# A change to a kernel

A Trainium2 kernel in raw Bass. Each change is traced through the code before it is run; then its result is given, and at the end why.

## The inputs

The reference program's inputs, by name, type and shape:

~~~text
x: float32 [8, 256, 256]
cond_64: float32 [8, 64]
fside_16xSxS_0: float32 [16, 256, 256]
mask_BxS_bk0: bool [8, 256]
L0_cond_wt: float32 [8, 256]
L0_cond_wg: float32 [8, 64]
L0_cond_w_gate: float32 [8, 256, 128]
L0_cond_w_up: float32 [8, 256, 128]
L0_cond_w_down: float32 [8, 128, 256]
L0_cond_sw_gate: float32 [256, 256]
L0_cond_sw_up: float32 [256, 256]
L0_cond_sw_down: float32 [256, 256]
L0_ffn_Wg: float32 [256, 8]
L0_ffn_bg: float32 [8]
L0_ffn_W1: float32 [8, 256, 512]
L0_ffn_b1: float32 [8, 512]
L0_ffn_W2: float32 [8, 512, 256]
L0_ffn_b2: float32 [8, 256]
L1_cond_g_in: float32 [256]
L1_cond_null_attn_bias: float32 [16]
L1_cond_Wq: float32 [256, 1024]
L1_cond_Wkv: float32 [256, 128]
L1_cond_Wo: float32 [1024, 256]
L1_cond_g_out: float32 [256]
L1_ffn_gate_w: float32 [16, 256]
L1_ffn_expert_bias: float32 [16]
L1_ffn_w1: float32 [16, 128, 256]
L1_ffn_b1: float32 [16, 128]
L1_ffn_w2: float32 [16, 256, 128]
L1_ffn_b2: float32 [16, 256]
L1_ffn_w3: float32 [16, 128, 256]
L1_ffn_b3: float32 [16, 128]
L1_ffn_sw1: float32 [256, 256]
L1_ffn_sb1: float32 [256]
L1_ffn_sw2: float32 [256, 256]
L1_ffn_sb2: float32 [256]
L1_ffn_sw3: float32 [256, 256]
L1_ffn_sb3: float32 [256]
~~~

## The kernel

This version passes the check below. Parts that the changes do not touch are left out, as marked.

~~~python
from contextlib import ExitStack
import concourse.bass as bass
from concourse import mybir
F32 = mybir.dt.float32
F16 = mybir.dt.float16
I32 = mybir.dt.int32
U32 = mybir.dt.uint32
U8 = mybir.dt.uint8
ALU = mybir.AluOpType
ACT = mybir.ActivationFunctionType
AX_X = mybir.AxisListType.X
P = 128
BATCH, SEQ, DIM = 8, 256, 256
# ... lines 14 to 16 left out
PAIRS = 2 * TOKENS
# ... lines 18 to 22 left out
HEADS, DH = 16, 64
# ... lines 24 to 33 left out
NPAIR = HEADS // 2
# ... lines 35 to 65 left out
class Ring:
    def __init__(self, sem, name, depth=RING, part_of=None):
        self.sems = part_of.sems[:depth] if part_of else [sem(f"{name}{r}") for r in range(depth)]
        self.count = part_of.count if part_of else [0] * depth
class RingOf(Ring):
    def __init__(self, *parts):
        self.sems = [s for ring, a, z in parts for s in ring.sems[a:z]]
        self.count = [n for ring, a, z in parts for n in ring.count[a:z]]
class Again(Ring):
    def __init__(self, *parts):
        self.sems, self.count = [s for s, n in parts], [n for s, n in parts]
class Use:
    def __init__(self, ring, tiles, dmas=1):
        self.sems, self.dmas = ring.sems, dmas
        self.before = list(ring.count)
        depth = len(ring.sems)
        for r in range(depth):
            ring.count[r] += 16 * dmas * len(range(r, tiles, depth))
        self.after = list(ring.count)
# ... lines 85 to 143 left out
class Attention:
    def __init__(self, sem, loads):
# ... lines 146 to 174 left out
        self.blocks_stored = None
        self.blocks_loaded = None
# ... lines 177 to 183 left out
def build(nc, io):
    ctx = ExitStack()
    with ctx:
# ... lines 187 to 213 left out
        c_wo = c_wo.rearrange("p (j n) -> p j n", j=NPAIR)
# ... lines 215 to 352 left out
        ffn_y = [b[:, 0:DIM] for b in (psY, psM)]
        rows_x = psX[:, :].rearrange("p (k i n) -> p k i n", k=KD, i=QT)
        keys_values_x = psX[:, 0:SEQ]
        values_x = psX[:, SEQ:SEQ + QT * DH].rearrange("p (i n) -> p i n", i=QT)
        y0_dram = nc.dram_tensor("y0_scratch", [TOKENS, DIM], F32, kind="Internal").ap()
        d_in = nc.dram_tensor("d_rows", [16 * TOKENS, ZROW], F32, kind="Internal").ap()
        blocks_dram = nc.dram_tensor("c_blocks", [4, 4, P, PIECE], F32, kind="Internal").ap()
        def by_tile(dram):
            return dram.rearrange("(t p) d -> t p d", p=P)
        def dram_tile(dram, t):
            return by_tile(dram)[bass.ds(t, 1), :, :].rearrange("o p d -> (o p) d")
        consts_made = sem("consts_made")
        first_loaded = sem("first_loaded")
        consts_loaded = sem("consts_loaded")
        x_loaded = sem("x_loaded")
        logitsT_done, logitsT_ready = sem("logitsT_done"), sem("logitsT_ready")
        def done_dmas(use, s0, off):
            each, depth = 16 * use.dmas, len(use.sems)
            return (each // depth) * s0 + each * (off // depth + 1) + use.before[off % depth]
        def wait_dma(eng, use, s0, off):
            eng.wait_ge(use.sems[off % len(use.sems)], done_dmas(use, s0, off))
        def wait_slot_free(eng, use, s0, off):
            wait(eng, use.sems[off % RING], done_dmas(use, s0, off) - 16 * use.dmas)
        def wait_dmas(eng, use):
            for s, n in zip(use.sems, use.after):
                eng.wait_ge(s, n)
        slots_stored, results_moved, tokens_stored = (Ring(sem, n) for n in ("slots_stored", "results_moved", "tokens_stored"))
        rows_gathered_deep = Ring(sem, "rows_gathered", ROWS_DEEP)
        rows_gathered = Ring(sem, "rows_gathered", ROWS, part_of=rows_gathered_deep)
        w1_loaded = Ring(sem, "w1_loaded")
        x_chunk = Use(slots_stored, RING)
        def slot_rows(f, off):
            ring = d_rows if f.name == "df" else rows
            return ring[:, off % len(f.loaded.sems), 0:DIM]
        def rows_landed(f, s0, off):
            return f.loaded.sems[off % len(f.loaded.sems)], done_dmas(f.loaded, s0, off)
        def stage(name, experts, src, loads, eps):
            s = Stage(sem, name, experts, src, 16 * loads, eps)
            s.pair_dram = nc.dram_tensor(f"{name}_pairs", [PAIRS + s.NT * P, DIM], F32, kind="Internal").ap() if name != "a" else None
            s.slot_dram = nc.dram_tensor(f"{name}_slots", [s.NT * P, DIM], F32, kind="Internal").ap() if name == "a" else None
            s.slots_stored = {"a": lambda: Use(slots_stored, (s.NT + 1) // PAIR), "b": lambda: Use(results_moved, s.NT), "d": lambda: None}[name]()
            s.gathered = Use(results_moved, TT, dmas=2) if name == "a" else None
            s.all_routed = 3 if name == "b" else 2
            s.experts = (s.routed, 1) if name == "d" else (s.experts_known, 4)
            s.token_stored = Use(tokens_stored, TT) if name == "b" else None
            return s
        def ffn(name, n, hw, hk, kind, st, w_in, w_out, b_in, b_out):
            f = Ffn(sem, name, n, hw, hk, kind, st, w_in, w_out, b_in, b_out)
            f.loaded = Use(rows_gathered_deep if kind == "leaky" else rows_gathered, n) if kind != "silu" else None
            f.outs = n if kind == "gelu" else (n + 1) // PAIR
            f.h_read = f.h_pre if kind == "gelu" else f.h_ready
            return f
        A = stage("a", 8, io["x"], 4, 1e-20)
        B = stage("b", 8, y0_dram, 3, 1e-9)
        D = stage("d", 16, None, 20, 1e-10)
        fA = ffn("af", A.NT, 256, 1, "leaky", st=A,
                 w_in=lambda j, k, t: a_wr[:, t % (DEEP * PAIR), k * 2 * P + j * P:k * 2 * P + (j + 1) * P],
                 w_out=lambda j, e: one(a_down, e), b_in=None, b_out=None)
        fB = ffn("bf", B.NT, 512, 4, "gelu", st=B,
                 w_in=lambda j, k, r: b_w1[:, r, (k * 4 + j) * P:(k * 4 + j + 1) * P],
                 w_out=lambda j, e: b_w2[:, bass.ds(e, 1), j, :].rearrange("p o n -> p (o n)"),
                 b_in=lambda e: one(b_b1, e).unsqueeze(2).to_broadcast([P, 4, P]), b_out=lambda e: one(b_b2, e))
        fD = ffn("df", D.NT, 256, 1, "silu", st=D,
                 w_in=lambda j, k, t: d_wr[:, t % (DEEP * PAIR), k * 2 * P + j * P:k * 2 * P + (j + 1) * P],
                 w_out=lambda j, e: one(d_w2, e), b_in=lambda j, e: d_b13[:, j, bass.ds(e, 1)], b_out=lambda e: one(d_b2, e))
        a_xT = a_xT.rearrange("p (k t) -> p k t", k=KD)
        def a_x_of(k, q):
            return a_xT[:, k, q * QUAD * P:(q + 1) * QUAD * P]
        def d_x_of(k, q):
            both = acc[:, QUAD * q:QUAD * q + QUAD, :].rearrange("p t n -> p (t n)")
            return both.rearrange("p (b k n) -> p b k n", b=QUAD // QT, k=KD)[:, :, k, :]
        A.rt, B.rt = rt_a, rt_b
        A.shared = Shared(sem, "as", A.tokT_ready, QUAD, a_x_of, a_hT.rearrange("p (r c t) -> p r c t", r=2, c=CHUNKS),
                          a_parts.rearrange("p (r n t) -> p r n t", r=KEPT, n=2), a_sgu, a_sdown, None)
        B.shared = None
        D.shared = Shared(sem, "ds", D.tokT_ready, QUAD // QT, d_x_of, None, d_parts, d_s13, d_s2, d_sb13)
        B.token_ready, D.token_ready = A.combined, sem("d_token_ready")
        D.dispatched = Use(RingOf((rows_gathered_deep, ROWS, ROWS_DEEP)), 4 * BATCH)
        A.ffn, B.ffn, D.ffn = fA, fB, fD
        fA.tiles, fD.tiles = (lambda f: lambda p: range(PAIR * p, min(PAIR * p + PAIR, f.n)))(fA), (lambda f: lambda p: range(PAIR * p, min(PAIR * p + PAIR, f.n)))(fD)
# ... lines 433 to 438 stand in the diff
        class Experts:
            def __init__(self, eng, f, depth=RING):
                self.eng, self.f, self.depth = eng, f, depth
                self.registers = [eng.alloc_register(f"{f.name}_expert{r}") for r in range(depth)]
            def fetch(self, s0, o):
                if live(s0, o, self.f.n):
                    self.eng.reg_load(self.registers[o % self.depth], tile_expert[0:1, bass.ds(s0 + o, 1)])
            def of(self, o):
                return self.eng.snap(self.registers[o % self.depth], min_val=0, max_val=self.f.st.E - 1)
        def logits_of(st, a, z):
            bank, at = (psL, 0) if a < HALF else (psM, HALF)
            return bank[:, (a - at) * st.E:(z - at) * st.E]
        def pe_turn_tokens(pe, st, rows, t, banks, u):
            wait(pe, st.tokT_ready, t - len(banks) + 1)
            for k in range(KD):
                last = pe.transpose(banks[u % len(banks)][:, k, :], rows[:, k * P:(k + 1) * P], ident[:, :])
            last.then_inc(st.tok_turned, 1)
        def pe_warm(pe):
            pe.wait_ge(consts_made, 2)
            for _ in range(8):
                pe.matmul(psM[:, 0:P], ones_f[:, :], ones_f[:, :], start=True, stop=True)
        def pe_cond_logits(pe):
            pe.wait_ge(cond_step, 1)
            pe.matmul(psM[:, 0:64], ones_f[0:64, :], cg[:, :, :].rearrange("p b e -> p (b e)"), start=True, stop=True
                      ).then_inc(cond_step, 1)
        def pe_router_quads(pe, st, w):
            def turn_back(q):
                pe.wait_ge(logitsT_ready, q + 1)
                for t in range(QUAD * q, QUAD * q + QUAD):
                    at = (t % QUAD) * P
                    pe.transpose(logits_of(st, t, t + 1), logitsT[0:st.E, q % 2, at:at + P], ident[0:st.E, 0:st.E]
                                 ).then_inc(st.logits_done, 1)
            def direct(q):
                for t in range(QUAD * q, QUAD * q + QUAD):
                    pe.wait_ge(st.tokT_ready, t + 1)
                    for k in range(KD):
                        last = pe.matmul(logits_of(st, t, t + 1), a_xT[:, k, t * P:(t + 1) * P], w[:, k, :],
                                         start=(k == 0), stop=(k == KD - 1))
                    last.then_inc(st.logits_done, 1)
            quads = TT // QUAD
            for q in range(quads + 1):
                if q < quads:
                    pe.wait_ge(x_chunk.sems[q], 16)
                for t in range(QUAD * q, min(QUAD * q + QUAD, TT)):
                    pe_turn_tokens(pe, st, acc[:, t, :], t, quad_x, t)
                if q == 1:
                    pe.wait_ge(first_loaded, 16 * len(first))
                    pe_cond_logits(pe)
                if 1 <= q < quads:
                    pe.wait_ge(st.tokT_ready, QUAD * q)
                    for k in range(KD):
                        last = pe.matmul(psH[0:st.E, (q - 1) % 2, :], w[:, k, :],
                                         st.shared.x_of(k, q - 1), start=(k == 0), stop=(k == KD - 1))
                    last.then_inc(logitsT_done, 1)
                if q == quads:
                    pe.wait_ge(cond_step, 3)
                if q >= 2:
                    turn_back(q - 2)
                if q == quads:
                    direct(q - 1)
        def pe_router_turn(pe, st, t):
            pe.wait_ge(st.token_ready, t + 1)
            pe_turn_tokens(pe, st, xr[:, t % RING, :], t, router_x, t)
        def pe_router_logits(pe, st, w, t):
            pe.wait_ge(st.tokT_ready, t + 1)
            for k in range(KD):
                last = pe.matmul(logits_of(st, t, t + 1), xrT[:, t % 2, k, :], w[:, k, :],
                                 start=(k == 0), stop=(k == KD - 1))
            last.then_inc(st.logits_done, 1)
        def pe_keep_clock(pe, n):
            for _ in range(n):
                pe.transpose(psY[:, 0:P], ident[:, :], ident[:, :])
        def pe_counts(pe, st):
            n = TT * st.E
            pe.wait_ge(st.onehot_ready, 2)
            oh_et = oh16[:, 0:n].rearrange("p (t e) -> p e t", e=st.E)
            pe.matmul(psM[:, 0:n], before16[:, :], oh_et, start=True, stop=True)
            pe.matmul(psM[:, n:2 * n], ones16[:, :], oh_et, start=True, stop=True).then_inc(st.prefix_done, 1)
        def pe_expert_row(pe, st):
            pe.wait_ge(st.experts_known, 2)
# ... lines 519 to 650 left out
        def act_shared_rest_d(act, sh):
            act.wait_ge(D.routed, D.all_routed)
            act.wait_ge(sh.h_ready, UNITS)
            wait_dmas(act, D.slots_stored)
# ... lines 655 to 849 left out
        def ask_w1(eng, experts, f, s0, o):
            experts.fetch(s0, o)
            e = experts.of(o)
            eng.dma_start(b_w1[:, o % RING, :], io["b_w1"][bass.ds(e, 1), :, :].rearrange("o p n -> (o p) n")
                          ).then_inc(f.w1.sems[o % RING], 16)
# ... lines 855 to 882 left out
        def dve_ffn_b(dve, f):
            experts = Experts(dve, f)
            def body(s0, u):
# ... lines 886 to 892 left out
                if live(s0, u - 2, f.n):
# ... lines 894 to 896 left out
                    wait_slot_free(dve, f.st.slots_stored, s0, u - 2)
# ... lines 898 to 901 left out
        def dve_ffn_pairs(dve, f):
# ... lines 903 to 918 left out
            def results(p):
                n, stored = len(f.tiles(p)), f.st.slots_stored
# ... lines 921 to 1128 left out
                if st is B and t >= ROWS:
                    pool.wait_ge(f.turned, t - ROWS + 1)
                elif st is A and t >= ROWS_DEEP:
                    pool.wait_ge(f.turned, (t - ROWS_DEEP) // PAIR + 1)
                landed, _ = rows_landed(f, 0, t)
                pool.indirect_dma_start(out=slot_rows(f, t), out_offset=None, in_=st.src,
                                        in_offset=bass.IndirectOffsetOnAxis(ap=inv[:, t:t + 1], axis=0)).then_inc(landed, 16)
        def pool_scatter_rows(pool, st, t):
            if t == 0:
                pool.wait_ge(st.routed, 2)
            pool.wait_ge(st.ffn.y_out, t + 1)
            pool.indirect_dma_start(out=st.pair_dram, out_offset=bass.IndirectOffsetOnAxis(ap=home[:, t:t + 1], axis=0),
                                    in_=ys[:, t % RING, :], in_offset=None).then_inc(st.slots_stored.sems[t % RING], 16)
        def pool_scatter_results(pool, st):
            f = st.ffn
            for t in range(st.NT):
                if t % PAIR == 0:
                    pool.wait_ge(f.y_out, t // PAIR + 1)
                    pool.wait_ge(st.homed, 2 * (t // PAIR) + 2)
                pool.indirect_dma_start(out=st.pair_dram, out_offset=bass.IndirectOffsetOnAxis(ap=home[:, t:t + 1], axis=0),
                                        in_=d_ys[:, t % ROWS, :], in_offset=None).then_inc(st.slots_stored.sems[t % ROWS], 16)
        def sp_load_rows(sp, st):
            f = st.ffn
            sp.wait_ge(*st.experts)
            wait_dmas(sp, st.dispatched)
            at = [sp.alloc_register(f"{f.name}_start{r}") for r in range(RING)]
            for t in range(f.n):
                if t >= ROWS:
                    p = (t - ROWS) // PAIR
                    sp.wait_ge(f.turned, p + 1)
                    sp.wait_ge(st.homed, 2 * p + 2)
                sp.reg_load(at[t % RING], tile_start[0:1, t:t + 1])
                row = sp.snap(at[t % RING], min_val=0, max_val=16 * TOKENS - P)
                sp.dma_start(d_rows[:, t % ROWS, :], d_in[bass.ds(row, P), :]).then_inc(f.loaded.sems[t % ROWS], 16)
        def load_results(eng, st, tiles):
            for t in tiles:
                if t < TT - SUMMED:
                    eng.dma_start(pair_rows_d[:, t, :, :], pair_rows(st, t)).then_inc(st.gathered.sems[t], 16)
                else:
                    own = t - (TT - SUMMED)
                    eng.dma_start(sum_rows[:, own, :, :], pair_rows(st, t)).then_inc(st.summed.sems[own], 16)
        def sp_combine(sp, st):
            wait_dmas(sp, st.slots_stored)
            load_results(sp, st, range(0, TT - SUMMED))
            for t in range(TT):
                sp.wait_ge(st.combined, t + 1)
                sp.dma_start(dram_tile(io["out"], t), x2[:, t, :]).then_inc(out_stored.sems[t % RING], 16)
            wait_dmas(sp, out_stored)
        def pool_slots(pool, st, between=None):
            behind = ROWS + 3
            for t in range(ROWS, st.NT + behind):
                if t >= behind:
                    pool_scatter_rows(pool, st, t - behind)
                if t < st.NT:
                    pool_gather_rows(pool, st, t, t + 1)
                if between is not None:
                    between(pool, t)
        def pool_gather_results(pool, st):
            pool.wait_ge(st.routed, st.all_routed)
            wait_dmas(pool, st.slots_stored)
            for t in range(TT):
                if t >= RING:
                    pool.wait_ge(st.combined, t - RING + 1)
                for c in range(2):
                    pool.indirect_dma_start(out=gat[:, t % RING, c, :], out_offset=None, in_=st.slot_dram,
                                            in_offset=bass.IndirectOffsetOnAxis(ap=slot_u[:, c * TT + t:c * TT + t + 1], axis=0)
                                            ).then_inc(st.gathered.sems[t % RING], 16)
        def pair_rows(st, t):
            pairs = st.pair_dram[0:PAIRS, :].rearrange("(t p c) d -> t p c d" if st is D else "(c t p) d -> t p c d", c=2, p=P)
            return pairs[bass.ds(t, 1), :, :, :].rearrange("o p c d -> (o p) c d")
        def sp_store_slots(sp, st):
            f, tiles = st.ffn, by_tile(st.slot_dram).rearrange("t p d -> p t d")
            for p in range(f.outs):
                n, at = len(f.tiles(p)), PAIR * (p % 2)
                sp.wait_ge(f.y_out, p + 1)
                sp.dma_start(tiles[:, PAIR * p:PAIR * p + n, :], ys[:, at:at + n, :]).then_inc(st.slots_stored.sems[p % RING], 16)
        def sp_store_tokens(sp, st, store):
            def body(s0, u):
                sp.wait_ge(st.combined, s0 + u + 1)
                store(s0, u)
# ... lines 1209 to 1217 stand in the diff
                last = pe.matmul(psM[:, 0:DIM], nv2[:, 0:1].to_broadcast([P, P]), c_wo[:, j, :], start=(j == 0), stop=(j == NPAIR - 1))
            last.then_inc(C.null_mm, 1)
        def pe_queries(pe, k, j, odd, b):
            if j == 0:
                pe.wait_ge(C.xnT_ready, 2 * b + 2)
            wait(pe, C.qr_ready, k if k < 2 else k - k % 2)
            for c in range(KD):
                last = pe.matmul(psY[:, (k % 2) * SEQ:(k % 2 + 1) * SEQ], c_wq[:, c, j * P:(j + 1) * P], c_xnT[:, odd, c, :],
                                 start=(c == 0), stop=(c == KD - 1))
            last.then_inc(C.qr_mm, 1)
        def pe_scores(pe, p, j, b):
            pe.wait_ge(C.qr_ready, p + 1)
            if j == 0:
                pe.wait_ge(C.kvT_ready, 3 * b + 2)
            wait(pe, C.score_ready, 2 * (p - 1))
            for i, (a, z) in enumerate(((0, KEYS0), (KEYS0, KEYS))):
                for o in range(2):
                    half = slice(DH * o, DH * o + DH)
                    last = pe.matmul(psS[j % 2][:, o, a:z], c_qr[half, j % 2, i * P:(i + 1) * P], c_kT[half, i:i + z - a],
                                     start=True, stop=True)
            last.then_inc(C.s_mm, 1)
        def pe_sum(pe, p, j, b):
            wait_dma(pe, C.blocks_loaded, 0, p)
            if j == 0:
                pe.wait_ge(C.v_ready, b + 1)
            wait(pe, C.o_ready, p - p % 2)
            sums = psL[:, :].rearrange("p (i r a q) -> p i r a q", i=QT, r=2, q=32)[:, :, p % 2, :, :]
            weights = c_x2[p % 4][:, :, 0:2 * (QT + 1), :].rearrange("p a (o i) q -> p o i a q", o=2)
            for n, queries, blocks in ((0, slice(0, QT), slice(0, QT)), (1, slice(1, QT), slice(QT, QT + 1))):
                for o in range(2):
                    last = pe.matmul(sums[DH * o:DH * o + DH, queries, :, :],
                                     c_v[:, b % 2, n, :], weights[:, o, blocks, :, :], start=(n == 0), stop=(n == 1))
            last.then_inc(C.pv_mm, 1)
        def pe_out(pe, p, j, b):
            pe.wait_ge(C.o_ready, p + 1)
            if j == 0:
                wait(pe, C.out_raw, 2 * b)
            for i in range(QT):
                last = pe.matmul(psM[:, i * DIM:(i + 1) * DIM], c_oT[:, i, p % 2, :], c_wo[:, j, :],
                                 start=(j == 0 and i == 0), stop=(j == NPAIR - 1), skip_group_check=True)
            last.then_inc(C.wo_mm, 1)
        def pe_rows(pe, b):
            pe.wait_ge(C.xn_ready, 2 * b + 2)
            wait(pe, C.v_ready, b)
            if b >= 3:
                pe.wait_ge(D.tokT_ready, b - 2)
            for i in range(QT):
                for k in range(KD):
                    last = pe.transpose(rows_x[:, k, i, :], c_xn[:, i, k * P:(k + 1) * P], ident[:, :])
            last.then_inc(C.xn_turned, 1)
        def pe_kv(pe, b, odd):
            pe.wait_ge(C.xnT_ready, 2 * b + 2)
            for k in range(KD):
                last = pe.matmul(keys_values_x, c_wkv[:, k, :], c_xnT[:, odd, k, :],
                                 start=(k == 0), stop=(k == KD - 1))
            last.then_inc(C.kv_mm, 1)
        def pe_v_turn(pe, b):
            pe.wait_ge(C.kvT_ready, 3 * b + 3)
            for i in range(QT):
                last = pe.transpose(values_x[:, i, :], c_vT[DH:P, i * P:(i + 1) * P], ident[DH:P, DH:P])
            last.then_inc(C.v_turned, 1)
        def pe_z_turn(pe, b):
            if b == BATCH - 1:
                pe.wait_ge(D.psx_read, 2 * b - 1)
            elif b == BATCH - 2:
                pe.wait_ge(D.tokT_ready, b)
            else:
                pe.wait_ge(C.v_ready, b + 3)
            pe.wait_ge(D.token_ready, 4 * b + 2)
            for i in range(QT):
                for k in range(KD):
                    last = pe.transpose(rows_x[:, k, i, :], d_stage[:, b % 2, 0, i, k * P:(k + 1) * P], ident[:, :])
            last.then_inc(D.tok_turned, 1)
        def pe_z_logits(pe, b, bank):
            pe.wait_ge(D.tokT_ready, b + 1)
            zT = acc[:, QT * b:QT * b + QT, :].rearrange("p i n -> p (i n)").rearrange("p (k i n) -> p k i n", k=KD, i=QT)
            for i in range(QT):
                for k in range(KD):
                    last = pe.matmul(bank[:, 16 * i:16 * i + 16], zT[:, k, i, :], d_gw[:, k, :], start=(k == 0), stop=(k == KD - 1))
            last.then_inc(D.logits_done, 1)
# ... lines 1298 to 1340 left out
        def pe_batch(pe, b, odd, first, last):
            pairs = NPAIR * BATCH
            for k in range(NPAIR // 2):
                a = NPAIR * b + 2 * k
                x = a - LAG
                for p in (a + 2, a + 3):
                    if p < pairs:
                        pe_scores(pe, p, p % NPAIR, p // NPAIR)
                for s in (x, x + 1):
                    if s >= 0:
                        pe_sum(pe, s, s % NPAIR, s // NPAIR)
# ... lines 1352 to 1359 left out
                for p in (a + 4, a + 5):
                    if p < pairs:
                        pe_queries(pe, p, p % NPAIR, p // NPAIR % 2, p // NPAIR)
                if k == 2 and last:
                    pe.wait_ge(D.weights_loaded, D.loads)
                    pe.wait_ge(C.qr_ready, pairs)
# ... lines 1366 to 1368 left out
                for s in (x, x + 1):
                    if s >= 0:
                        pe_out(pe, s, s % NPAIR, s // NPAIR)
# ... lines 1372 to 1386 left out
        def pe_attention(pe):
# ... lines 1388 to 1399 left out
            first = NPAIR * (BATCH - 1)
            for j in range(NPAIR - LAG, NPAIR, 2):
                for i in (j, j + 1):
                    pe_sum(pe, first + i, i, BATCH - 1)
                if j == NPAIR - LAG:
# ... lines 1405 to 1455 left out
        def act_load_d(act, p):
            n = p - NPAIR - 12
# ... lines 1458 to 1481 left out
        def act_batch(act, b, odd, first, last):
            for j in range(NPAIR):
                p = 8 * b + j
                more = not (last and j == NPAIR - 1)
                if first and j == 5:
                    act_rowsT(act, b + 1, 1 - odd)
                if j % 2 == 0 and p + 2 < NPAIR * BATCH:
# ... lines 1489 to 1530 left out
        def dve_first_batch(dve):
            for i, landed in enumerate((first_pair.sems[0], C.pairs_loaded)):
                row = x2[:, i, :]
                dve.wait_ge(landed, first_pair.after[0] if i == 0 else 16)
# ... lines 1535 to 1574 left out
        def dve_blocks(dve, p, j, o):
            n = ORDER.index(o)
            dve.wait_ge(C.p_ready, 4 * p + 2 * n + 2)
            if p >= 4 and n == 0:
                wait_dma(dve, C.blocks_stored, 0, p - 4)
            nc.vector.transpose(out=c_x1[p % 4][:, :, (QT + 1) * o:(QT + 1) * (o + 1), :].rearrange("p b i q -> p i b q"),
                                in_=c_p[:, j % 2, o, 1:1 + BLOCK].rearrange("p (i b q) -> p i b q", b=4, q=32)).then_inc(C.blocks_turned, 1)
        def dve_o(dve, p):
            dve.wait_ge(C.pv_mm, p + 2)
            wait_dma(dve, C.blocks_loaded, 0, p)
            wait_dma(dve, C.blocks_loaded, 0, p + 1)
# ... lines 1586 to 1747 left out
        def dve_batch(dve, b, odd, first, last):
            for j in range(NPAIR):
                p = 8 * b + j
                more = not (last and j == NPAIR - 1)
# ... lines 1752 to 1777 left out
        def dve_attention(dve):
# ... lines 1779 to 1795 left out
            for j in range(NPAIR - LAG - 2, NPAIR, 2):
                dve_o(dve, NPAIR * (BATCH - 1) + j)
# ... lines 1798 to 1881 left out
        def pool_dispatch(pool, b, n):
# ... lines 1883 to 1888 left out
            pool.indirect_dma_start(out=d_in, out_offset=bass.IndirectOffsetOnAxis(ap=t_dest[:, b % 2, n:n + 1], axis=0),
                                    in_=d_stage[:, b % 2, c, i, :], in_offset=None).then_inc(D.dispatched.sems[n], 16)
        def pool_batch(pool, b, odd, first, last):
            for j in range(NPAIR):
                p = 8 * b + j
                over = (j + 2) // NPAIR
                for n, o in enumerate(ORDER):
                    early = j == 6 and b + 2 < BATCH
                    h = 2 * j + n - 12 if early else 2 * j + n if first else 2 * j + n + 2
                    due = early or (h <= 2 * QT and not last)
                    if due:
                        pool_pairs_wait(pool, b + 2 if early else b + 1, h)
                    if j == 4 and n == 0:
                        pool.wait_ge(C.xn_ready, 2 * b + 2)
                    if not (last and over):
                        pool_bm(pool, b + over, p + 2, (j + 2) % NPAIR, o)
                    if due:
                        pool_pairs(pool, b + 2 if early else b + 1, h)
                    if (j, n) == ((3, 0) if first else (2, 1)) and not last:
                        pool_row_rstd(pool, b + 1)
                    if j == 4 and n == 0:
                        pool_add_bias(pool, b)
                    if j in (4, 5) and b >= 3:
                        pool_dispatch(pool, b - 3, 2 * (j - 4) + n)
                    if j == 6 and n == 1 and last:
                        pool_stage_free(pool, b - 1, 0)
                        pool_stage_free(pool, b - 1, 1)
                        for m in range(2 * QT):
                            pool_dispatch(pool, b - 2, m)
                    if (j, n) == ((7, 0) if last else (6, 1)) and not first:
                        pool_out_rstd(pool, b - 1)
                    if j == 7 and n == 1 and not first:
                        pool.wait_ge(C.z_step, 2 * b)
                        pool_z(pool, b - 1)
                        pool_z_again(pool, b - 1)
        def pool_biases(pool, t):
            n = t - RING - 20
            if n == 0:
                pool.wait_ge(C.loaded, C.loads)
            if n in (0, 1):
                a = (0, KEYS - 1)[n]
                pool.tensor_copy(c_bias[:, :, a:a + 1].rearrange("p h o -> p (h o)"), nullb[:, :]).then_inc(C.bias_ready, 1)
            elif n in (2, 4):
                a = (1, KEYS0 + P)[(n - 2) // 2]
                own = c_bias[:, :, a:a + P].rearrange("p h (b k) -> p h b k", b=4)
                pool.affine_select(out=own, in_=own, compare_op=ALU.is_ge, fill=-HIDDEN_KEY, base=0,
                                   pattern=[[0, HEADS], [-1, 4], [-4, 32]], channel_multiplier=1).then_inc(C.bias_ready, 1)
            elif n == 6:
                pool.memset(stage_flat, 0.0).then_inc(C.bias_ready, 1)
        def pool_attention(pool):
            for mask in c_mp:
                for a in (0, KEYS - 1):
                    pool.memset(mask[:, a:a + 1], 0.0).then_inc(C.bias_ready, 1)
            pool.wait_ge(C.bias_ready, 9)
            for p in range(2):
                for o in ORDER:
                    pool_bm(pool, 0, p, p, o)
            pool_row_rstd(pool, 0)
            batches(pool, pool_batch)
            pool_out_rstd(pool, BATCH - 1)
            pool.wait_ge(C.z_step, 2 * BATCH)
            pool_z(pool, BATCH - 1)
            pool_z_again(pool, BATCH - 1)
            for b in (BATCH - 2, BATCH - 1):
                for n in range(2 * QT):
                    pool_dispatch(pool, b, n)
        def sp_first_pairs(sp):
            for landed, i in ((first_pair.sems[0], 0), (C.pairs_loaded, 1)):
                sp.dma_start(c_gat[:, i, :, :], pair_rows(B, i)).then_inc(landed, 16)
        def sp_pairs(sp, b):
            wait(sp, B.combined, 2 * b)
            for i in range(QT):
                sp.dma_start(c_gat[:, i, :, :], pair_rows(B, 2 * b + i)).then_inc(C.pairs_loaded, 16)
        def sp_clear_rows(sp):
            sp.wait_ge(C.bias_ready, 5)
            first_rows = d_in.rearrange("(e s) n -> e s n", e=16)[:, 0:P, :].rearrange("e p n -> p e n")
            sp.dma_start(first_rows, stage_zero.unsqueeze(1).to_broadcast([P, 16, ZROW])).then_inc(D.zeroed, 16)
        def sp_store_blocks(sp, p):
            r = p % 4
            sp.wait_ge(C.blocks_turned, 3 * p + 3)
# ... lines 1969 to 1975 stand in the diff
            wait(sp, C.o_ready, p - 3)
            if p >= 2:
                wait_dma(sp, C.blocks_loaded, 0, p - 2)
            sp.dma_start(c_x2[p % 4].rearrange("p a n q -> p a (n q)"), blocks_dram[r].rearrange("a s m -> s a m")
                         ).then_inc(C.blocks_loaded.sems[p % 2], 16)
        def sp_attention(sp):
            sp_clear_rows(sp)
            wait_dmas(sp, B.slots_stored)
            sp_first_pairs(sp)
            sp_pairs(sp, 1)
# ... lines 1986 to 1998 stand in the diff
            load_broadcast(sp, d_b2, "d_b2", D.weights_loaded)
        def weighted(st, c, u, t, dst, base):
            return nc.vector.scalar_tensor_tensor(out=dst, in0=gat[:, u, c, :], scalar=gates[:, c, t:t + 1], in1=base,
                                                  op0=ALU.mult, op1=ALU.add)
        block = ctx.enter_context(nc.Block())
        out_stored = Use(tokens_stored, TT)
        first = [(a_wt, "a_wt"), (condT, "condT"), (a_wgT, "a_wgT")]
        small = [(b_wg, "b_wg"), (d_gw, "d_gw"), (g_in, "g_in"),
                 (nv2, "nv2"), (nk2, "nk2")]
        spread = [(b_bg, "b_bg"), (d_eb, "d_eb"), (g_out, "g_out"), (d_sb2, "d_sb2"), (nvb, "nvb"), (nullb, "nullb"), (mask8, "mask")]
        again = Again((A.weights_loaded, A.loads), (B.weights_loaded, B.loads), (C.loaded, C.loads), (first_loaded, 16 * len(first)),
                      (consts_loaded, 16 * (len(small) + len(spread))), (x_loaded, 16), (D.zeroed, 16), (C.pairs_loaded, 16 * (TT - 1)))
        D.gathered = Use(RingOf((rows_loaded, 0, ROWS), (again, 0, 2)), TT - SUMMED)
        D.summed = Use(RingOf((again, 2, 2 + SUMMED)), SUMMED)
        def load_all(eng, pairs, s):
            for dst, name in pairs:
                eng.dma_start(dst[:], io[name]).then_inc(s, 16)
        @block.sync
        def _(sp):
            x_tiles = io["x"].rearrange("(t p) d -> p t d", p=P)
            for q in range(TT // QUAD):
                sp.dma_start(acc[:, q * QUAD:(q + 1) * QUAD, :], x_tiles[:, q * QUAD:(q + 1) * QUAD, :]
                             ).then_inc(x_chunk.sems[q], 16)
            for dst, name in ((a_sgu, "a_sgu"), (a_sdown, "a_sdown"), (a_gu, "a_gu"), (a_down, "a_down")):
                sp.dma_start(dst, io[name]).then_inc(A.weights_loaded, 16)
            load_all(sp, small, consts_loaded)
            for dst, name in spread:
                load_broadcast(sp, dst[:], name, consts_loaded)
            sp.dma_start(b_w2, io["b_w2"]).then_inc(B.weights_loaded, 16)
            sp.dma_start(b_b1, io["b_b1"]).then_inc(B.weights_loaded, 16)
            load_broadcast(sp, b_b2, "b_b2", B.weights_loaded)
            def store_y0(s0, u):
                sp.dma_start(dram_tile(y0_dram, s0 + u), xr[:, u, :]).then_inc(B.token_stored.sems[u], 16)
            sp_store_slots(sp, A)
            sp_store_tokens(sp, A, store_y0)
            sp_first_w1(sp, fB)
            sp.wait_ge(fB.turned, RING)
            sp.dma_start(x2[:, :, :], x_tiles).then_inc(x_loaded, 16)
            for n, (dst, name) in enumerate(((c_wq, "c_wq"), (c_wkv, "c_wkv"), (c_wo, "c_wo"))):
                sp.wait_ge(fB.turned, 2 * RING + 2 * n)
                sp.dma_start(dst, io[name]).then_inc(C.loaded, 16)
            bias = io["fside"].rearrange("h (i p) j -> i p h j", p=P)
            sp.dma_start(c_bias[:, :, 1:KEYS0], bias[0, :, :, 0:P]).then_inc(C.loaded, 16)
            sp.wait_ge(fB.turned, 4 * RING)
            sp.dma_start(c_bias[:, :, KEYS0:KEYS - 1], bias[1]).then_inc(C.loaded, 16)
            sp_attention(sp)
            sp_load_rows(sp, D)
            sp_combine(sp, D)
        @block.scalar
        def _(act):
            load_all(act, first, first_loaded)
            act_router_quads(act, A)
            act_route(act, A)
            act_shared_keep(act, A.shared, 0)
            act_experts(act, A)
            act_shared_keep(act, A.shared, 1)
            act_expert_row(act, A)
            act_rows(act, A)
            act_shared_keep(act, A.shared, 2)
            act_ffn_pairs(act, fA)
            act_shared_rest_a(act, A.shared)
            act_route(act, B)
            act_experts(act, B)
            act_expert_row(act, B)
            act_rows(act, B)
            nc.scalar.activation(a_wgT[:, :], a_wgT[:, :], ACT.Gelu)
            act_ffn_b(act, fB)
            act_attention(act)
            act_dispatch_end(act)
            act_ffn_pairs(act, fD)
            act_shared_rest_d(act, D.shared)
        n_consts = 16 * (len(small) + len(spread))
        cond_step = sem("cond_step")
        @block.gpsimd
        def _(pool):
            pool.memset(ident[:, :], 0.0).then_inc(consts_made, 1)
            pool.memset(ones_f[:, :], 1.0).then_inc(consts_made, 1)
            pool.memset(minus_half[:, :], -0.5).then_inc(consts_made, 1)
            pool.memset(ones16[:, :], 1.0).then_inc(consts_made, 1)
            pool.memset(not_first[:, :, :], 1.0).then_inc(consts_made, 1)
# ... lines 2079 to 2266 left out
~~~

## The check

Each version is built for the chip and then run in the instruction-level simulator with its race detector on. The run must end, and the outputs must be finite and agree with the reference within bounds. A version can fail by a data race, a semaphore race, a deadlock, NaN or inf, wrong values, a read of memory that it has not written, or a refusal by the build. The simulator fills memory that was never written with NaN and refuses most reads of bytes that still belong to an earlier tile. The race detector takes semaphore waits and drains, with what follows from them, as order. Queue order serves between TensorE's matmuls and transposes, except in the row-tile case below; on another engine it does not order a compute instruction's write after an earlier compute instruction's read, whatever the distance. It also counts as data races, when nothing orders them, two engines on one PSUM bank and 32-partition quadrant, reads included; two matmuls from different row tiles of one tiling mode into one bank and quadrant; and two Pool instructions in which different Q7 cores both read or both write the same 16 partitions, the cores being counted from each operand's start partition. A wait on an engine's compute instruction covers its earlier compute instructions. Most reads of SBUF or PSUM bytes last written under another tensor's name are refused, padding included.

## Change 1, to the kernel above

~~~diff
--- before.py
+++ after.py
@@ -433,6 +433,7 @@
         fA.w_ring, fA.w_of = a_wr, lambda e: a_gu[:, bass.ds(e, 1), :, :].rearrange("p o k n -> p (o k n)")
         fD.w_ring, fD.w_of = d_wr, lambda e: d_w13[:, bass.ds(e, 1), :, :].rearrange("p o k n -> p (o k n)")
         fB.w1 = Use(w1_loaded, fB.n)
+        blocks_stored = Use(slots_stored, NPAIR * BATCH)
         rows_loaded = RingOf((w1_loaded, 0, RING), (slots_stored, 0, RING))
         fD.loaded = Use(rows_loaded, fD.n)
         D.slots_stored = Use(rows_gathered, fD.n)
@@ -1209,9 +1210,9 @@
             steps(sp, TT, body, 0, 0)
         C = Attention(sem, 16 * 5)
         first_pair = Use(tokens_stored, 1)
-        C.blocks_stored = Use(RingOf((tokens_stored, 0, 2)), NPAIR * BATCH)
+        C.blocks_stored = blocks_stored
         C.blocks_loaded = Use(RingOf((tokens_stored, 2, 4)), NPAIR * BATCH)
-        tokens_stored.count = C.blocks_stored.after + C.blocks_loaded.after
+        tokens_stored.count = tokens_stored.count[0:2] + C.blocks_loaded.after
         def pe_null(pe):
             pe.wait_ge(C.kT_fixed, 2)
             for j in range(NPAIR):
@@ -1969,7 +1970,7 @@
             if p >= 4:
                 wait_dma(sp, C.blocks_loaded, 0, p - 4)
             sp.dma_start(blocks_dram[r].rearrange("a (k b) m -> (a k) (b m)", b=4), c_x1[p % 4].rearrange("p b n q -> p (b n q)")
-                         ).then_inc(C.blocks_stored.sems[p % 2], 16)
+                         ).then_inc(C.blocks_stored.sems[p % 4], 16)
         def sp_load_blocks(sp, p):
             r = p % 4
             wait_dma(sp, C.blocks_stored, 0, p)
@@ -1986,13 +1987,16 @@
             sp.wait_ge(fB.y_out, B.NT)
             pairs = NPAIR * BATCH
             for a in range(0, pairs, 2):
-                for p in (a, a + 1):
-                    sp_store_blocks(sp, p)
-                for p in (a, a + 1):
-                    sp_load_blocks(sp, p)
+                sp_store_blocks(sp, a)
+                if a >= 2:
+                    for p in (a - 2, a - 1):
+                        sp_load_blocks(sp, p)
+                sp_store_blocks(sp, a + 1)
                 for e in (a - NPAIR, a - NPAIR + 1):
                     if 0 <= e < 8:
                         sp.dma_start(d_w13[:, e:e + 1, :, :], io["d_w13"][:, e:e + 1, :, :]).then_inc(D.weights_loaded, 16)
+            for p in (pairs - 2, pairs - 1):
+                sp_load_blocks(sp, p)
             sp.wait_ge(C.o_ready, pairs)
             sp.wait_ge(D.weights_loaded, D.loads)
             sp.dma_start(d_w13[:, 8:16, :, :], io["d_w13"][:, 8:16, :, :]).then_inc(D.weights_loaded, 16)
~~~

### Trace

1. The hunks in order.
   - Hunk 1 makes `blocks_stored = Use(slots_stored, NPAIR * BATCH)` after `fB.w1` and before `rows_loaded`.
   - Hunk 2 points `C.blocks_stored` at it, and rebuilds `tokens_stored.count` from its own first two entries plus `C.blocks_loaded.after`.
   - Hunk 3 lets store p increment `sems[p % 4]` instead of `sems[p % 2]`.
   - Hunk 4 reorders SP: store a, loads a-2 and a-1, store a+1, the d_w13 pieces, and after the loop loads 62 and 63.
   - Buffers touched are `c_x1[p % 4]`, `c_x2[p % 4]` and `blocks_dram[p % 4]`.

2. Does the ring have four semaphores? The old line `C.blocks_stored.after + C.blocks_loaded.after` rebuilt the whole of `tokens_stored.count` from two lists of two. `x_chunk = Use(slots_stored, RING)` is indexed by q in 0..3. RING is therefore 4, and `p % 4` matches `use.sems[off % len(use.sems)]` in `wait_dma`.

3. Are the values right? `done_dmas` gives 16*(p//4 + 1) + before[p % 4]. Store 0 gives before[0]+16, store 5 gives before[1]+32, and store 63 gives before[3]+256. `Use` adds 16*16 = 256 to each entry. Every wait equals what the stores deliver.

4. Is `before` correct for `slots_stored`? Its users in construction order are `x_chunk`, then stage a's `Use(slots_stored, ...)`, then the blocks. Stage b uses `results_moved` and stage d uses `rows_gathered`. At run time SP issues the x loads, then `sp_store_slots(sp, A)`, then attention. `rows_loaded` copies the counts after hunk 1, so `fD.loaded.before[4..7]` includes the 256. `sp_load_rows` runs after `sp_attention`, so construction and execution agree. `D.gathered` takes `rows_loaded` counts after `fD.loaded`, so it also carries the 256.

5. Can an old waiter on `slots_stored` be met by a block store, or a block waiter by a D load? Stage a's stores are waited for in full by `pool_gather_results`, before y0 exists. The first block store comes after `sp.wait_ge(fB.y_out, B.NT)`, which stage a's results feed. On the far side, DVE's last wait in `dve_blocks` is for store 59. SP reaches `sp_load_rows` only after `sp.wait_ge(C.o_ready, pairs)`, behind the last `dve_o`. SP's own wait for store 63 is in load 63. No increment overlaps a foreign wait.

6. `tokens_stored` bookkeeping. `first_pair = Use(tokens_stored, 1)` raises count[0] by 16. The slice [0:2] keeps that, with no block increments on those two semaphores now. `blocks_loaded` takes entries 2 and 3, each up by 32*16 = 512. `out_stored` is built later from these counts and its sixteen stores match. DVE's wait on `first_pair.after[0]` can be met only by that one load before the output stores.

7. First trips on SP.
   - a=0: store 0, no loads, store 1.
   - a=2: store 2, load 0, load 1, store 3.
   - a=4: store 4 waits for load 0, issued at a=2; then load 2 and load 3; store 5 waits for load 1, also issued.
   - Middle, a=30: store 30 waits for load 26, issued at a=28. Loads 28 and 29 follow, and store 31 waits for load 27.
   - Last, a=62: store 62 waits for load 58, issued at a=60. Loads 60 and 61, then store 63 waits for load 59, then loads 62 and 63.
   
   Each load is issued exactly once and none is awaited on SP before its issue.

8. Is DRAM slot reuse ordered? Store p rewrites `blocks_dram[p % 4]` and first waits for load p-4. Load p waits for the full completion of store p. The Trainium skill's DMA page says queue order does not order DMAs and only the full semaphore count does, and both directions have such a wait.

9. Can two stores share one semaphore in flight? Store a+2 now starts before load a has waited for store a, so two semaphores would have been ambiguous. With four, store p shares with store p-4. Load p-4 waited for that before store p: for p=a it ran at iteration a-2, and for p=a+1 load a-3 did also. The DMA page's warning about two DMAs filling one count does not apply.

10. Does load order spoil the two-deep `blocks_loaded`? Load p waits for load p-2 before issue, so one is in flight per semaphore. Store a+1 waits for load a-3 after load a-1 was issued on the same semaphore. Load a-1 had itself waited for load a-3, so that value is already established on SP.

11. SBUF reuse. `dve_blocks` waits for store p-4 before writing `c_x1[p % 4]`. The wait names the new semaphore through `C.blocks_stored`. Load p still has `wait(sp, C.o_ready, p - 3)`, which frees `c_x2[p % 4]` after pair p-4. `pe_sum` and `dve_o` wait for `blocks_loaded`, whose numbering is untouched.

12. Is there a new cycle? Loads a-2 and a-1 now need the turned blocks of pair a, 3a+3. On PE, `pe_scores` for a and a+1 comes in the iteration labelled a-2, before the sums a-2-LAG, so it follows only sums up to a-3-LAG. The tail `range(NPAIR - LAG, NPAIR, 2)` makes LAG even, and the guard `s >= 0` makes it positive, so at least 2. Sum a-2 comes no earlier than PE iteration a, after scores a+2 and a+3. The DVE tail `range(NPAIR - LAG - 2, NPAIR, 2)` puts `dve_o(a-2)` about LAG+2 pairs behind, at DVE step a+2 or later. The exact place of `dve_blocks(a)` inside `dve_batch` is left out. Only a turn delayed two whole pairs with LAG = 2 would close a cycle, and nothing printed shows that.

13. The other direction: does a load now hold a store too long? Before store a+1, load a-1 wants `o_ready` at a-4, from `dve_o(a-6)`. That `dve_o` is at DVE step a-4+LAG. DVE needs store a+1 only at `dve_blocks(a+5)`. For LAG of 2 to 8, the step is at most a+4. The old order demanded `o_ready` a-2 at load a+1, before store a+2, a stricter demand, so slack grows.

14. The d_w13 pieces at a=8..14 still follow store a+1, so `blocks_turned` 3(a+1)+3 precedes them. The `o_ready` demand ahead of them falls from a-2 to a-4 (6 to 4 at a=8). The alias of d_w13 is left out. The visible release is `fB.y_out`, which stays. Counts on `D.weights_loaded` are unchanged, and the last piece still follows `o_ready` 64.

15. Weighing. No count, slot or semaphore disagrees. Remaining risks are the unseen DVE placement and a d_w13 alias freed by attention progress, both unlikely. The riskiest new access is store a+2 running ahead of load a. It is closed by `wait_dma(sp, C.blocks_loaded, 0, p - 4)` with the four-deep `C.blocks_stored.sems[p % 4]`. The forecast is that the version passes.

Verdict before the run: it passes the check (chance of passing: 86 in 100).

### Result

The version passed the check. It also gave the right result on a Trainium2 chip.

## Why change 1 passed

A near version failed with a semaphore race:

~~~text
SemaphoreRace: SP (I-211) waits for semaphore $114 tokens_stored0 >= 96, which can be met by SP (I-205) (incremented it to 96) and also by SP (I-209) (incremented it to 112): on hardware the wait may pass after either.
~~~

From that version to this one:

~~~diff
--- before.py
+++ after.py
@@ -434,4 +434,5 @@
         fD.w_ring, fD.w_of = d_wr, lambda e: d_w13[:, bass.ds(e, 1), :, :].rearrange("p o k n -> p (o k n)")
         fB.w1 = Use(w1_loaded, fB.n)
+        blocks_stored = Use(slots_stored, NPAIR * BATCH)
         rows_loaded = RingOf((w1_loaded, 0, RING), (slots_stored, 0, RING))
         fD.loaded = Use(rows_loaded, fD.n)
@@ -1210,7 +1211,7 @@
         C = Attention(sem, 16 * 5)
         first_pair = Use(tokens_stored, 1)
-        C.blocks_stored = Use(RingOf((tokens_stored, 0, 2)), NPAIR * BATCH)
+        C.blocks_stored = blocks_stored
         C.blocks_loaded = Use(RingOf((tokens_stored, 2, 4)), NPAIR * BATCH)
-        tokens_stored.count = C.blocks_stored.after + C.blocks_loaded.after
+        tokens_stored.count = tokens_stored.count[0:2] + C.blocks_loaded.after
         def pe_null(pe):
             pe.wait_ge(C.kT_fixed, 2)
@@ -1970,5 +1971,5 @@
                 wait_dma(sp, C.blocks_loaded, 0, p - 4)
             sp.dma_start(blocks_dram[r].rearrange("a (k b) m -> (a k) (b m)", b=4), c_x1[p % 4].rearrange("p b n q -> p (b n q)")
-                         ).then_inc(C.blocks_stored.sems[p % 2], 16)
+                         ).then_inc(C.blocks_stored.sems[p % 4], 16)
         def sp_load_blocks(sp, p):
             r = p % 4
~~~

The easiest place to break is store a+2, which SP now issues before load a has waited for store a. The rule, from both the message and the Trainium skill's DMA page, is that two DMAs in flight must not share a semaphore when a wait counts only one of them and the other's increment is ordered neither after that wait nor after the increments it counted.

The near version kept `sems[p % 2]` on `tokens_stored`. The count on `tokens_stored0` is 64 from `Use(tokens_stored, TT)`, with TT = 16 over four semaphores. `first_pair` makes it 80, store 0 makes it 96 and store 2 makes it 112. Load 0 waits for 96 after both stores are issued, which likely makes I-205 store 0, I-209 store 2 and I-211 the wait of load 0. The message gives exactly 96 and 112.

Here `sems[p % 4]` with `Use(slots_stored, NPAIR * BATCH)` puts stores 0 and 2 on different semaphores. Store p shares only with store p-4. Load p-4 has waited for store p-4, and `wait_dma(sp, C.blocks_loaded, 0, p - 4)` comes before store p. The old kernel was safe with two, because loads a and a+1 waited for both stores before store a+2. The near version was stopped by the simulator; its behaviour on a chip was not run.

The trace in hindsight. The forecast was right. Step 9 decided it: it saw that two semaphores would be ambiguous under the new order and showed that four are not. Steps 3 to 5 closed the moved counts. Steps 12 and 13 leaned on the left-out `dve_batch` body and the unprinted LAG, and step 14 on the unseen place of `d_w13`. The simulator pass shows no deadlock or detected race there, and the chip gave the right result; neither run reveals those lines.

To carry over. When loads are moved behind later stores on one queue, count how many stores can be issued before the first one's wait, and, where a wait counts only one of them, give each its own semaphore unless other waits already order their increments. Then check that the counts of both the old and new semaphore rings follow the move.
